# A change to a kernel

A Trainium2 kernel in raw Bass. Each change is traced through the code before it is run; then its result is given, and at the end why.

## The inputs

From the reference program:

~~~python
kernel_name = 'mk_vit_tower_cls_d1_tok_img1024_r4_96278c'
~~~

The reference program's inputs, by name, type and shape:

~~~text
x: float32 [64, 3, 96, 96]
cls_tok: float32 [1, 1, 256]
L0_tok_W_lin: float32 [256, 768]
L0_tok_b_lin: float32 [256]
L0_tok_class_token: float32 [1, 1, 256]
L0_tok_position_embeddings: float32 [1, 37, 256]
L0_attn_w_qkv: float32 [768, 256]
L0_attn_w_proj: float32 [256, 256]
L0_attn_b_proj: float32 [256]
L0_attn_w_dwc: float32 [256, 3]
L0_attn_b_dwc: float32 [256]
L0_ffn_gate_w: float32 [8, 256]
L0_ffn_gate_b: float32 [8]
L0_ffn_rms_w: float32 [8]
L0_ffn_w1: float32 [8, 256, 512]
L0_ffn_b1: float32 [8, 512]
L0_ffn_w2: float32 [8, 512, 256]
L0_ffn_b2: float32 [8, 256]
~~~

## The kernel

This version passes the check below. Parts that the changes do not touch are left out, as marked.

~~~python
from contextlib import ExitStack
import concourse.bass as bass
from concourse import mybir
F32 = mybir.dt.float32
F32R = mybir.dt.float32r
ALU = mybir.AluOpType
ACT = mybir.ActivationFunctionType
AX = mybir.AxisListType.X
IMAGES, CHAN, SIDE, PATCH = 64, 3, 96, 16
GRID = SIDE // PATCH
PATCHES = GRID * GRID
SEQ = PATCHES + 2
D = 256
KT = D // 128
PIX = CHAN * PATCH * PATCH
PKT = PIX // 128
# ... lines 17 to 22 stand in the diff
PTOK = IMG * PATCHES
TI = 3
TT = TI * SEQ
TILE0 = [0, 3, 5]
# ... lines 27 to 32 stand in the diff
LN_EPS = 1e-5
RMS_EPS = 1.1920928955078125e-07
GATE_SCALE = 2.0
NORM_EPS = 1e-6
GBUF = 2
SBUF_G = 3
# ... lines 39 to 60 stand in the diff
        b1_sb = sb("b1_sb", [128, MT])
        row_sb = sb("row_sb", [TT, D + 2 * EXPERTS])
        con_sb = sb("con_sb", [128, 128 + 128 + HPK + TI])
        ident = con_sb[:, 0:128]
        block_mask = con_sb[:, 128:256]
        head_mask = con_sb[:, 256:256 + HPK]
        img_mask = con_sb[0:TT, 256 + HPK:256 + HPK + TI]
# ... lines 68 to 75 left out
        b_proj = row_sb[:, 0:D]
        gate_b = row_sb[:, D:D + EXPERTS]
        rms_w = row_sb[:, D + EXPERTS:D + 2 * EXPERTS]
# ... lines 79 to 81 left out
        neg_half = sb("neg_half", [TT, NT])
        feat_h = sb("feat_h", [128, KT, IMG, SEQ])
        tok_hb = sb("tok_hb", [TT, NT, D])
        tok_a = sb("tok_a", [TT, NT, D])
        tok_b = sb("tok_b", [TT, NT, D])
# ... lines 87 to 92 stand in the diff
        g_lo = sb("g_lo", [128, SBUF_G, TOK], F32R)
        q_spread = sb("q_spread", [128, KT, NT, TI * TT])
        v_masked = sb("v_masked", [TT, 2, KT, KVW])
        kvx = sb("kvx", [128, PKT * PTOK])
        kv_sb = kvx[:, 0:2 * KT * TI * NUMW].rearrange("p (b k i n) -> p b k i n", b=2, k=KT, i=TI)
        x_sb = kvx[:, :].rearrange("p (k n) -> p k n", k=PKT)
        wide = sb("wide", [128, 2 * NT * D + GBUF * TOK])
        tok_h2c = wide[0:TT, 0:NT * D].rearrange("p (t d) -> p t d", t=NT)
        tok_h2n = wide[0:TT, NT * D:2 * NT * D].rearrange("p (t d) -> p t d", t=NT)
        gel = wide[:, 2 * NT * D:].rearrange("p (b n) -> p b n", b=GBUF)
        stage = wide[:, 0:STAGES * 512].rearrange("p (s n) -> p s n", s=STAGES)
# ... lines 104 to 106 left out
        var_e = sb("var_e", [TT, NT])
        rstd = sb("rstd", [TT, NT])
        k_sum = sb("k_sum", [TT, NT * HEADS])
        k_inv = sb("k_inv", [TT, NT * HEADS])
        z_inv = sb("z_inv", [TT, NT * HEADS])
# ... lines 112 to 118 stand in the diff
        ps_tok01 = ps_a[0:TT, 0:2, :].rearrange("p b n -> p (b n)")[:, 0:NT * D].rearrange("p (t d) -> p t d", t=NT)
        ps_tok23 = ps_a[0:TT, 2:4, :].rearrange("p b n -> p (b n)")[:, 0:NT * D].rearrange("p (t d) -> p t d", t=NT)
        ps_feat01 = ps_a[:, 0:2, 0:TOK]
        ps_feat23 = ps_a[:, 2:4, 0:TOK]
# ... lines 123 to 132 stand in the diff
        patch_ps = sem("patch_ps")
        h_feat = sem("h_feat")
        h_tok = sem("h_tok")
        stat1 = sem("stat1")
        rstd1 = sem("rstd1")
# ... lines 138 to 144 stand in the diff
        q_cube = sem("q_cube")
        kv_ps = sem("kv_ps")
        k_relu = sem("k_relu")
        k_sq = sem("k_sq")
        k_cube = sem("k_cube")
        k_total = sem("k_total")
        k_recip = sem("k_recip")
        k_norm = sem("k_norm")
        v_ready = sem("v_ready")
        kvp_ps = sem("kvp_ps")
        kvp_sb = sem("kvp_sb")
        num_ps = sem("num_ps")
        z_ready = sem("z_ready")
        o_tok = sem("o_tok")
# ... lines 159 to 164 stand in the diff
        rstd2 = sem("rstd2")
        xn2 = sem("xn2")
        x2_ps = sem("x2_ps")
        x2_f = sem("x2_f")
        logit_ps = sem("logit_ps")
        gate_v = sem("gate_v")
        gate_rms = sem("gate_rms")
# ... lines 172 to 174 left out
        h2_moved = sem("h2_moved")
# ... lines 176 to 182 left out
        out_sb = sem("out_sb")
        stored = sem("stored")
        GSTEPS = 15
# ... lines 186 to 191 stand in the diff
        def _(sp):
            sp.dma_start(x_sb, x_p[0]).then_inc(ld_x, 16)
            sp.dma_start(lin_sb[:, :, :], w_lin).then_inc(ld_lin, 16)
            sp.dma_start(vec_sb[:, :, :], vecs).then_inc(ld_small, 16)
# ... lines 196 to 208 stand in the diff
                sp.wait_ge(num_ps, (c + 1) * NT + NT)
                sp.dma_start(x_sb, x_p[c + 2]).then_inc(ld_x, 16)
            def store(c):
                sp.wait_ge(out_sb, c * NT + NT)
                sp.dma_start(out[c, 0:2 * TT, :].rearrange("(t p) d -> p t d", t=2),
                             tok_b[:, 0:2, :]).then_inc(stored, 16)
                sp.dma_start(out[c, 2 * TT:TOK, :], tok_b[3 * TT - TOK:TT, 2, :]).then_inc(stored, 16)
            with sp.Fori(0, CHUNKS - 2) as c:
# ... lines 217 to 222 left out
        def _(pe):
            def patch(p, mt):
                if mt == 0:
                    pe.wait_ge(ld_x, 16 * p + 16)
                for k in range(PKT):
                    mm = pe.matmul(ps_a[:, mt, 0:PTOK], lin_sb[:, k, mt * 128:mt * 128 + 128],
                                   x_sb[:, k, :], start=(k == 0), stop=(k == PKT - 1))
                mm.then_inc(patch_ps, 1)
            def to_tok(dst, src, done):
                for t in range(NT):
                    for k in range(KT):
                        mm = pe.transpose(dst[:, t, k * 128:k * 128 + 128], src[:, k, feat_toks[t]], ident)
                mm.then_inc(done, 1)
            def to_feat(dst, src, done):
                for t in range(NT):
                    for k in range(KT):
                        mm = pe.transpose(dst[:, k, feat_toks[t]], src[:, t, k * 128:k * 128 + 128],
                                          ident[0:TT, 0:TT])
                mm.then_inc(done, 1)
# ... lines 242 to 322 stand in the diff
                    pe.wait_ge(x2_lo_ok, c + 1)
                if m >= 2:
                    pe.wait_ge(gelu_ok, c * MT + m - 1)
                for k in range(KT):
                    mm = three_passes(ps_h[:, m % 2, 0:TOK], slice(k * 128, k * 128 + 128), m,
                                      x2_hi[:, k, :], x2_lo[:, k, :], k == 0, k == KT - 1)
                mm.then_inc(hid_ps, 1)
            def back(c, m):
                pe.wait_ge(g_lo_ok, c * MT + m + 1)
                for k in range(KT):
                    mm = three_passes(ps_y[:, k, 0:TOK], slice(256 + k * 128, 256 + k * 128 + 128), m,
                                      g_hi[:, m % SBUF_G, :], g_lo[:, m % SBUF_G, :], m == 0, m == MT - 1)
                mm.then_inc(y_part, 1)
            def body(c, with_attend, with_patch):
                for m in range(MT):
                    hidden(c, m)
                    if with_attend:
                        attend(c + 1, m)
# ... lines 341 to 367 stand in the diff
            body(CHUNKS - 1, False, False)
        @block.scalar
        def _(act):
# ... lines 371 to 382 stand in the diff
                            act.wait_ge(stored, 32 * c + 32)
# ... lines 384 to 410 stand in the diff
                    if m >= GBUF:
# ... lines 412 to 434 stand in the diff
            body(CHUNKS - 1, False)
        @block.vector
        def _(dve):
            def f32(ap):
                return ap.bitcast(F32)
            def layer_stats(a, src, stat):
                base = a * LSTEPS
                for t in range(NT):
                    dve.bn_stats(stats[:, t, :], src[:, t, :]).then_inc(stat, 1)
# ... lines 444 to 449 left out
                dve.tensor_scalar(ls[:, 4, :], ls[:, 2, :], 1.0 / D, LN_EPS, ALU.mult, ALU.add).then_inc(stat, 1)
                dve.tensor_scalar(mean[:, :], ls[:, 0, :], 0.5, None, ALU.mult).then_inc(stat, 1)
                dve.wait_ge(stat, base + NT + 6)
                dve.scalar_tensor_tensor(out=var_e[:, :], in0=ls[:, 3, :], scalar=0.25, in1=ls[:, 4, :],
                                         op0=ALU.mult, op1=ALU.add).then_inc(stat, 1)
            def normalise(a, src, done):
                for t in range(NT):
                    dve.tensor_scalar(tok_a[:, t, :], src[:, t, :], mean[:, t:t + 1], rstd[:, t:t + 1],
                                      ALU.subtract, ALU.mult).then_inc(done, 1)
# ... lines 459 to 529 stand in the diff
                        for k in range(KT):
                            dst = c_img[:, k, :, 1:SEQ] if side == 0 else c_img[:, k, :, 0:SEQ - 1]
                            src = o_img[:, k, :, 0:SEQ - 1] if side == 0 else o_img[:, k, :, 1:SEQ]
                            if side == 0:
                                dve.wait_ge(c_mid, a * KT + k + 1)
                            else:
# ... lines 536 to 556 stand in the diff
                    dve.tensor_reduce(gs[:, 0, :], lg[:, 1, :, :], AX, ALU.add).then_inc(gate_v, 1)
# ... lines 558 to 564 stand in the diff
                                      ALU.mult).then_inc(gate_v, 1)
                    dve.wait_ge(gate_v, a * GSTEPS + 5)
                    dve.tensor_tensor(lg[:, 4, :, :], lg[:, 3, :, :],
                                      rms_w.unsqueeze(1).to_broadcast([TT, NT, EXPERTS]), ALU.mult).then_inc(gate_v, 1)
                    dve.wait_ge(gate_v, a * GSTEPS + 6)
                    dve.tensor_reduce(gs[:, 3, :], lg[:, 4, :, :], AX, ALU.max).then_inc(gate_v, 1)
                    dve.wait_ge(gate_v, a * GSTEPS + 7)
# ... lines 572 to 577 stand in the diff
                dve.tensor_scalar(lg[:, 3, :, :], lg[:, 2, :, :], -1.0, 1.0, ALU.mult, ALU.add).then_inc(gate_v, 1)
                dve.wait_ge(gate_v, a * GSTEPS + 10)
                dve.reciprocal(lg[:, 4, :, :], lg[:, 3, :, :]).then_inc(gate_v, 1)
                dve.wait_ge(gate_v, a * GSTEPS + 11)
                dve.tensor_tensor(lg[:, 1, :, :], lg[:, 0, :, :], lg[:, 4, :, :], ALU.mult).then_inc(gate_v, 1)
                dve.wait_ge(gate_v, a * GSTEPS + 12)
                dve.tensor_reduce(gs[:, 4, :], lg[:, 1, :, :], AX, ALU.add).then_inc(gate_v, 1)
                dve.wait_ge(gate_v, a * GSTEPS + 13)
                dve.tensor_scalar(gs[:, 5, :], gs[:, 4, :], NORM_EPS, 1.0, ALU.mult, ALU.add).then_inc(gate_v, 1)
                dve.wait_ge(gate_v, a * GSTEPS + 14)
                dve.reciprocal(gate_n[:, :], gs[:, 5, :]).then_inc(gate_v, 1)
# ... lines 589 to 596 left out
            def add_position(p):
                for k in range(KT):
                    dve.wait_ge(patch_ps, p * KT + k + 1)
                    dve.tensor_tensor(feat_h[:, k, :, 2:SEQ],
                                      ps_a[:, k, 0:PTOK].rearrange("p (i s) -> p i s", i=IMG),
                                      pos_sb[:, k, :].unsqueeze(1).to_broadcast([128, IMG, PATCHES]),
                                      ALU.add).then_inc(h_feat, 1)
            def body(c, with_attend, with_patch):
                for m in range(MT):
                    dve.wait_ge(gelu_ok, c * MT + m + 1)
                    if m >= SBUF_G:
                        dve.wait_ge(y_part, c * MT + m - SBUF_G + 1)
                    dve.tensor_copy(g_hi[:, m % SBUF_G, :], gel[:, m % GBUF, :]).then_inc(g_hi_ok, 1)
# ... lines 610 to 627 stand in the diff
                dve.tensor_scalar(pos_sb[:, k, :], pos_raw[:, k, 1:SEQ - 1], blin_raw[:, k, :], None,
                                  ALU.add).then_inc(table, 1)
            for k in range(KT):
                dve.tensor_scalar(feat_h[:, k, :, 1], class_raw[:, k, :].to_broadcast([128, IMG]),
                                  pos_raw[:, k, 0:1], None, ALU.add).then_inc(table, 1)
            dve.tensor_copy(feat_h[:, 0, :, 0], cls_raw[:, 0, :].to_broadcast([128, IMG])).then_inc(table, 1)
            dve.tensor_copy(feat_h[:, 1, :, 0], cls_raw[:, 1, :].to_broadcast([128, IMG])).then_inc(table, 1)
            dve.tensor_scalar(w_mid[:, :], dwc[:, :, 1], 1.0, None, ALU.add).then_inc(table, 1)
            dve.tensor_reduce(b2_sum[:, :], b2_raw, AX, ALU.add).then_inc(table, 1)
            for b in range(2):
                for k in range(KT):
                    dve.tensor_copy(v_masked[:, b, k, TI * 128:KVW], img_mask).then_inc(table, 1)
            dve.wait_ge(table, TABLES)
# ... lines 641 to 653 stand in the diff
            body(CHUNKS - 2, True, False)
            body(CHUNKS - 1, False, False)
        @block.gpsimd
        def _(pool):
            pool.memset(q_spread[:, :, :, :], 0.0).then_inc(zeroed_p, 1)
            pool.memset(neg_half[:, :], -0.5).then_inc(zeroed_p, 1)
# ... lines 660 to 675 stand in the diff
    from concourse.bass_utils import run_bass_kernel_spmd
    g = {n: np.asarray(v) for n, v in inputs.items()}
    def rows_on_partitions(w):
        return w.reshape(-1, 128, w.shape[-1]).transpose(1, 0, 2)
    x = g["x"].reshape(CHUNKS, IMG, CHAN, GRID, PATCH, GRID, PATCH).transpose(0, 2, 4, 6, 1, 3, 5)
# ... lines 681 to 686 stand in the diff
                           g["L0_tok_b_lin"][:, None], g["L0_attn_w_dwc"], g["L0_attn_b_dwc"][:, None],
                           g["L0_ffn_b2"].T], axis=1)
    rows = np.concatenate([g["L0_attn_b_proj"], g["L0_ffn_gate_b"], g["L0_ffn_rms_w"]])
    heads = np.arange(128) // HD
    consts = np.concatenate([np.eye(128), heads[:, None] == heads[None, :],
                             heads[:, None] == np.arange(HPK)[None, :],
                             np.arange(128)[:, None] // SEQ == np.arange(TI)[None, :]], axis=1).astype(np.float32)
# ... lines 694 to 709 stand in the diff
    vit_block(nc, out=out.rearrange("(c i) s d -> c (i s) d", c=CHUNKS), **args)
    r = run_bass_kernel_spmd(nc, [sent], core_ids=[0])
    return r.results[0]["out"]
~~~

## The check

Each version is built for the chip and then run in the instruction-level simulator with its race detector on. The run must end, and the outputs must be finite and agree with the reference within bounds. A version can fail by a data race, a semaphore race, a deadlock, NaN or inf, wrong values, a read of memory that it has not written, or a refusal by the build. The simulator fills memory that was never written with NaN and refuses most reads of bytes that still belong to an earlier tile. The race detector takes semaphore waits and drains, with what follows from them, as order. Queue order serves between TensorE's matmuls and transposes, except in the row-tile case below; on another engine it does not order a compute instruction's write after an earlier compute instruction's read, whatever the distance. It also counts as data races, when nothing orders them, two engines on one PSUM bank and 32-partition quadrant, reads included; two matmuls from different row tiles of one tiling mode into one bank and quadrant; and two Pool instructions in which different Q7 cores both read or both write the same 16 partitions, the cores being counted from each operand's start partition. A wait on an engine's compute instruction covers its earlier compute instructions. Most reads of SBUF or PSUM bytes last written under another tensor's name are refused, padding included.

## Change 1, to the kernel above

~~~diff
--- before.py
+++ after.py
@@ -17,6 +17,8 @@
 HEADS, HD = 16, 16
 EXPERTS, HID = 8, 512
 MT = EXPERTS * HID // 128
+ATT_PIECES = 4
+PIECES = ATT_PIECES + MT
 CHUNKS = 8
 IMG = IMAGES // CHUNKS
 TOK = IMG * SEQ
@@ -27,6 +29,7 @@
 NT = len(TILE0)
 HPK = 128 // HD
 KVW = TI * 128 + TI
+DUP = 128
 KVE = 2 * NT * KT
 NUMW = 128 + HPK
 ATT_EPS = 1e-6
@@ -39,22 +42,22 @@
 LAG = 2
 STAGES = 4
 def kv_bank(j):
-    return j if j < 4 else j - 2
+    return (1, 0, 2, 1, 0, 2)[j]
 def spread(q, t):
     ap = q[:, :, t, :]
     (pitch, parts), (k_step, k_n), _ = ap.ap
     return bass.AP(ap.tensor, ap.offset, [[pitch, parts], [k_step, k_n], [TT + SEQ, TI], [1, SEQ]])
-def vit_block(nc, x_p, w_lin, w_qkv, w_proj, gate_w, w_ffn, vecs, b1, rows, consts, out):
+def vit_block(nc, x_p, w_lin, gate_w, w_pieces, vecs, b1, rows, consts, out):
     with ExitStack() as ctx:
         def sb(name, shape, dt=F32):
             return ctx.enter_context(nc.sbuf_tensor(name, shape, dt))
         def sem(name):
             return ctx.enter_context(nc.semaphore(name))
-        ffn_hi = sb("ffn_hi", [128, MT, 512], F32R)
-        ffn_lo = sb("ffn_lo", [128, MT, 512], F32R)
+        w_hi = sb("w_hi", [128, PIECES, 512], F32R)
+        w_lo = sb("w_lo", [128, PIECES, 512], F32R)
         lin_sb = sb("lin_sb", [128, PKT, D])
-        qkv_sb = sb("qkv_sb", [128, KT, 3 * D])
-        proj_sb = sb("proj_sb", [128, KT, D])
+        qkv = [w[:, 0:3, :].rearrange("p a n -> p (a n)").rearrange("p (k n) -> p k n", k=KT) for w in (w_hi, w_lo)]
+        proj = [w[:, 3, :].rearrange("p (k n) -> p k n", k=KT) for w in (w_hi, w_lo)]
         gate_sb = sb("gate_sb", [128, KT, 128])
         NV = SEQ - 1 + 1 + 1 + 1 + 3 + 1 + EXPERTS
         vec_sb = sb("vec_sb", [128, KT, NV])
@@ -87,6 +90,8 @@
         feat_1 = sb("feat_1", [128, KT, TOK])
         feat_2 = sb("feat_2", [128, KT, TOK])
         feat_3 = sb("feat_3", [128, KT, TOK])
+        att_hi = sb("att_hi", [128, KT, TOK], F32R)
+        att_lo = sb("att_lo", [128, KT, TOK], F32R)
         x2_hi = sb("x2_hi", [128, KT, TOK], F32R)
         x2_lo = sb("x2_lo", [128, KT, TOK], F32R)
         g_hi = sb("g_hi", [128, SBUF_G, TOK], F32R)
@@ -112,7 +117,6 @@
         lg = sb("lg", [TT, 5, NT, EXPERTS])
         gs = sb("gs", [TT, 8, NT])
         gate_n = sb("gate_n", [TT, NT])
-        gate_c = sb("gate_c", [TT, NT])
         ps_a = ctx.enter_context(nc.psum_tensor("ps_a", [128, 4, 512], F32))
         ps_h = ctx.enter_context(nc.psum_tensor("ps_h", [128, 2, 512], F32))
         ps_y = ctx.enter_context(nc.psum_tensor("ps_y", [128, KT, 512], F32))
@@ -123,10 +127,10 @@
         ld_small = sem("ld_small")
         ld_lin = sem("ld_lin")
         ld_x = sem("ld_x")
-        ld_att = sem("ld_att")
+        ld_gate = sem("ld_gate")
         ld_stage = [sem(f"ld_stage{s}") for s in range(STAGES)]
-        w_hi_done = sem("w_hi_done")
-        w_lo_done = sem("w_lo_done")
+        hi_done = [sem(f"hi_done{s}") for s in range(STAGES)]
+        slot_free = [sem(f"slot_free{s}") for s in range(STAGES)]
         table = sem("table")
         zeroed_p = sem("zeroed_p")
         zeroed = sem("zeroed")
@@ -138,7 +142,8 @@
         hb_ready = sem("hb_ready")
         xn1 = sem("xn1")
         x1_ps = sem("x1_ps")
-        x1_sb = sem("x1_sb")
+        x1_hi = sem("x1_hi")
+        x1_lo = sem("x1_lo")
         q_ps = sem("q_ps")
         q_relu = sem("q_relu")
         q_sq = sem("q_sq")
@@ -159,6 +164,8 @@
         o_ps = sem("o_ps")
         c_mid = sem("c_mid")
         c_add = sem("c_add")
+        c_hi = sem("c_hi")
+        c_lo = sem("c_lo")
         proj_ps = sem("proj_ps")
         h2_ready = sem("h2_ready")
         stat2 = sem("stat2")
@@ -186,6 +193,7 @@
         LSTEPS = NT + 7
         TABLES = KT + KT + 4 + 2 * KT
         SPLIT = 2
+        SPLIT_POOL = STAGES - 1
         feat_toks = [slice(SEQ * i, SEQ * i + TT) for i in TILE0]
         block = ctx.enter_context(nc.Block())
         @block.sync
@@ -196,13 +204,11 @@
             sp.dma_start(con_sb[:, :], consts).then_inc(ld_small, 16)
             sp.dma_start(row_sb[:, :], rows).then_inc(ld_small, 16)
             sp.dma_start(b1_sb[:, :], b1).then_inc(ld_small, 16)
-            sp.dma_start(qkv_sb[:, :, :], w_qkv).then_inc(ld_att, 16)
-            sp.dma_start(proj_sb[:, :, :], w_proj).then_inc(ld_att, 16)
-            sp.dma_start(gate_sb[:, :, :], gate_w).then_inc(ld_att, 16)
-            for m in range(MT):
+            for m in range(PIECES):
                 if m >= STAGES:
-                    sp.wait_ge(w_lo_done, m - STAGES + 1)
-                sp.dma_start(stage[:, m % STAGES, :], w_ffn[m]).then_inc(ld_stage[m % STAGES], 16)
+                    sp.wait_ge(slot_free[m % STAGES], m // STAGES)
+                sp.dma_start(stage[:, m % STAGES, :], w_pieces[m]).then_inc(ld_stage[m % STAGES], 16)
+            sp.dma_start(gate_sb[:, :, :], gate_w).then_inc(ld_gate, 16)
             sp.wait_ge(num_ps, NT)
             sp.dma_start(x_sb, x_p[1]).then_inc(ld_x, 16)
             def load_next(c):
@@ -242,81 +248,94 @@
             def kv_tiles(tiles):
                 for t in tiles:
                     for k in range(KT):
-                        mm = pe.matmul(ps_a[0:TT, 1 + t, :], feat_1[:, k, feat_toks[t]],
-                                       qkv_sb[:, k, D:3 * D], start=(k == 0), stop=(k == KT - 1))
+                        for n, (x, w) in enumerate(((att_hi, qkv[0]), (att_hi, qkv[1]), (att_lo, qkv[0]))):
+                            mm = pe.matmul(ps_a[0:TT, 1 + t, :], x[:, k, feat_toks[t]], w[:, k, D:3 * D],
+                                           start=(k == 0 and n == 0), stop=(k == KT - 1 and n == 2))
                     mm.then_inc(kv_ps, 1)
+            def q_features(mt):
+                cols = slice(mt * 128, mt * 128 + 128)
+                for k in range(KT):
+                    for n, (w, x) in enumerate(((qkv[0], att_hi), (qkv[1], att_hi), (qkv[0], att_lo))):
+                        mm = pe.matmul(ps_a[:, 0, 0:TOK], w[:, k, cols], x[:, k, :],
+                                       start=(k == 0 and n == 0), stop=(k == KT - 1 and n == 2))
+                mm.then_inc(q_ps, 1)
             def kv_product(a, j):
                 t, k = j // KT, j % KT
-                if k == 0 or j == 3:
-                    pe.wait_ge(v_ready, a * NT + (NT if j >= 3 else t + 1))
-                if j >= 4:
-                    pe.wait_ge(kvp_sb, a * KVE + 2 * (j - 2) + 2)
-                pe.matmul(ps_a[:, kv_bank(j), 0:KVW], tok_a[:, t, k * 128:k * 128 + 128],
-                          v_masked[:, t % 2, k, :], start=True, stop=True).then_inc(kvp_ps, 1)
+                c0 = DUP if t == NT - 1 else 0
+                if k == 0:
+                    pe.wait_ge(v_ready, a * NT + t + 1)
+                if j >= 3:
+                    pe.wait_ge(kvp_sb, a * KVE + 2 * (j - 3) + 2)
+                pe.matmul(ps_a[:, kv_bank(j), c0:KVW], tok_a[:, t, k * 128:k * 128 + 128],
+                          v_masked[:, t % 2, k, c0:KVW], start=True, stop=True).then_inc(kvp_ps, 1)
+            def numerators(a, t):
+                pe.wait_ge(kvp_sb, a * KVE + 2 * KT * (t + 1))
+                for k in range(KT):
+                    for i in range(TI):
+                        kv = kv_sb[:, 1, k, TI - 1, :] if t == NT - 1 and i == 0 else kv_sb[:, t % 2, k, i, :]
+                        mm = pe.matmul(ps_a[0:TT, 1 + t, k * 256:k * 256 + NUMW],
+                                       q_spread[:, k, t, i * TT:i * TT + TT], kv, start=(i == 0), stop=(i == TI - 1))
+                mm.then_inc(num_ps, 1)
             def attend(a, s):
                 if s == 0:
                     pe.wait_ge(h_feat, a * KT + KT)
                     to_tok(ps_tok01, feat_h[:, :, :, :].rearrange("p k i s -> p k (i s)"), h_tok)
-                if s == 3:
+                if s == 4:
                     pe.wait_ge(xn1, a * NT + NT)
                     to_feat(ps_feat23, tok_a, x1_ps)
-                if s == 5:
-                    pe.wait_ge(x1_sb, a + 1)
+                if s == 6:
+                    pe.wait_ge(x1_lo, a + 1)
                     pe.wait_ge(hb_ready, a + 1)
-                    for mt in range(KT):
-                        for k in range(KT):
-                            mm = pe.matmul(ps_a[:, mt, 0:TOK], qkv_sb[:, k, mt * 128:mt * 128 + 128],
-                                           feat_1[:, k, :], start=(k == 0), stop=(k == KT - 1))
-                    mm.then_inc(q_ps, 1)
+                    kv_tiles([0, 1])
                 if s == 7:
-                    pe.wait_ge(q_relu, a + 1)
-                    kv_tiles([0, 1])
-                if s == 8:
                     kv_tiles([2])
-                if s == 12:
+                    q_features(0)
+                if s == 9:
+                    pe.wait_ge(q_relu, a * KT + 1)
+                    q_features(1)
+                if s == 11:
                     pe.wait_ge(k_norm, a + 1)
                     kv_product(a, 0)
+                    pe.wait_ge(q_relu, a * KT + KT)
                     kv_product(a, 1)
+                if s == 12:
                     kv_product(a, 2)
+                if s == 13:
+                    kv_product(a, 3)
                 if s == 14:
-                    kv_product(a, 3)
+                    kv_product(a, 4)
+                    kv_product(a, 5)
                 if s == 15:
-                    kv_product(a, 4)
-                if s == 16:
-                    kv_product(a, 5)
-                if s in (16, 17, 18):
-                    t = s - 16
-                    pe.wait_ge(q_cube, a * NT + t + 1)
-                    pe.wait_ge(kvp_sb, a * KVE + 2 * KT * (t + 1))
-                    for k in range(KT):
-                        for i in range(TI):
-                            mm = pe.matmul(ps_a[0:TT, t, k * 256:k * 256 + NUMW],
-                                           q_spread[:, k, t, i * TT:i * TT + TT],
-                                           kv_sb[:, t % 2, k, i, :], start=(i == 0), stop=(i == TI - 1))
-                    mm.then_inc(num_ps, 1)
-                if s == 20:
+                    pe.wait_ge(q_cube, a * NT + NT)
+                    numerators(a, 0)
+                if s == 17:
+                    numerators(a, 1)
+                if s == 18:
+                    numerators(a, 2)
+                if s == 21:
                     pe.wait_ge(o_tok, a + 1)
                     to_feat(ps_feat23, tok_a, o_ps)
-                if s == 23:
-                    pe.wait_ge(c_add, a * 2 * KT + 2 * KT)
+                if s == 25:
+                    pe.wait_ge(c_lo, a + 1)
                     for t in range(NT):
                         for k in range(KT):
-                            mm = pe.matmul(ps_tok01[:, t, :], feat_1[:, k, feat_toks[t]], proj_sb[:, k, :],
-                                           start=(k == 0), stop=(k == KT - 1))
+                            for n, (x, w) in enumerate(((att_hi, proj[0]), (att_hi, proj[1]), (att_lo, proj[0]))):
+                                mm = pe.matmul(ps_tok01[:, t, :], x[:, k, feat_toks[t]], w[:, k, :],
+                                               start=(k == 0 and n == 0), stop=(k == KT - 1 and n == 2))
                     mm.then_inc(proj_ps, 1)
-                if s == 26:
+                if s == 29:
                     pe.wait_ge(xn2, a * NT + NT)
                     to_feat(ps_feat23, tok_a, x2_ps)
-                if s == 28:
+                if s == 31:
                     pe.wait_ge(x2_f, a + 1)
                     for t in range(NT):
                         for k in range(KT):
-                            mm = pe.matmul(ps_a[0:TT, 0, t * 128:t * 128 + 128], feat_2[:, k, feat_toks[t]],
+                            mm = pe.matmul(ps_a[0:TT, 3, t * 128:t * 128 + 128], feat_2[:, k, feat_toks[t]],
                                            gate_sb[:, k, :], start=(k == 0), stop=(k == KT - 1))
                     mm.then_inc(logit_ps, 1)
             def three_passes(dst, w_cols, m, hi, lo, first, last):
-                for n, (w, x) in enumerate(((ffn_hi, hi), (ffn_lo, hi), (ffn_hi, lo))):
-                    mm = pe.matmul(dst, w[:, m, w_cols], x, start=(first and n == 0), stop=(last and n == 2))
+                for n, (w, x) in enumerate(((w_hi, hi), (w_lo, hi), (w_hi, lo))):
+                    mm = pe.matmul(dst, w[:, ATT_PIECES + m, w_cols], x, start=(first and n == 0), stop=(last and n == 2))
                 return mm
             def hidden(c, m):
                 if m == 0:
@@ -341,27 +360,32 @@
                     if m >= LAG:
                         back(c, m - LAG)
                 if with_patch:
-                    pe.wait_ge(gate_v, (c + 1) * GSTEPS + 1)
                     patch(c + 2, 0)
                 for m in range(MT - LAG, MT):
                     back(c, m)
                 if with_patch:
                     patch(c + 2, 1)
                 pe.wait_ge(y_feat, c * KT + KT)
+                if with_attend:
+                    pe.wait_ge(gate_v, (c + 1) * GSTEPS + 1)
                 to_tok(ps_tok23, feat_1, y_tok)
             pe.wait_ge(ld_lin, 16)
             for mt in range(KT):
                 patch(0, mt)
-            pe.wait_ge(ld_att, 48)
             pe.wait_ge(table, TABLES)
             pe.wait_ge(zeroed, 1)
             pe.wait_ge(ld_small, 64)
             for s in range(MT):
+                if s == 6:
+                    for r in range(STAGES):
+                        pe.wait_ge(slot_free[r], 1)
+                if s == 31:
+                    pe.wait_ge(ld_gate, 16)
                 attend(0, s)
-            pe.wait_ge(gate_v, 1)
             for mt in range(KT):
                 patch(1, mt)
-            pe.wait_ge(w_lo_done, MT)
+            for r in range(STAGES):
+                pe.wait_ge(slot_free[r], PIECES // STAGES)
             with pe.Fori(0, CHUNKS - 2) as c:
                 body(c, True, True)
             body(CHUNKS - 2, True, False)
@@ -371,12 +395,9 @@
             def attend(a, s, c=None):
                 if s == 4:
                     act.wait_ge(x1_ps, a + 1)
-                    act.activation(feat_1[:, :, :], ps_feat23, ACT.Copy).then_inc(x1_sb, 1)
-                if s == 6:
-                    act.wait_ge(q_relu, a + 1)
-                    act.activation(feat_3[:, :, :], feat_2[:, :, :], ACT.Square).then_inc(q_sq, 1)
-                if s in (9, 10, 13):
-                    t = {9: 0, 10: 1, 13: 2}[s]
+                    act.activation(att_hi[:, :, :], ps_feat23, ACT.Copy).then_inc(x1_hi, 1)
+                if s in (8, 9, 12):
+                    t = {8: 0, 9: 1, 12: 2}[s]
                     if t == 0:
                         act.wait_ge(k_relu, a + 1)
                         if c is not None:
@@ -384,27 +405,32 @@
                         act.activation(tok_b[:, :, :], tok_a[:, :, :], ACT.Square).then_inc(k_sq, 1)
                     if t == 2:
                         act.wait_ge(kvp_ps, a * NT * KT + KT)
-                    for i in range(TI):
+                    for i in range(1 if t == NT - 1 else 0, TI):
                         v = act.activation(v_masked[:, t % 2, :, i * 128:i * 128 + 128],
                                            ps_a[0:TT, 1 + t, D:2 * D].rearrange("p (k e) -> p k e", k=KT),
                                            ACT.Copy, scale=img_mask[:, i:i + 1])
                     v.then_inc(v_ready, 1)
+                if s == 11:
+                    act.wait_ge(q_relu, a * KT + KT)
+                    act.activation(feat_3[:, :, :], feat_2[:, :, :], ACT.Square).then_inc(q_sq, 1)
                 if s == 21:
                     act.wait_ge(o_ps, a + 1)
                     for k in range(KT):
                         act.activation(feat_1[:, k, :], ps_a[:, 2 + k, 0:TOK], ACT.Identity,
                                        bias=b_dwc[:, k, :], scale=w_mid[:, k:k + 1]).then_inc(c_mid, 1)
-                if s == 27:
+                if s == 23:
+                    act.wait_ge(c_add, a * 2 * KT + 2 * KT)
+                    act.activation(att_hi[:, :, :], feat_1[:, :, :], ACT.Copy).then_inc(c_hi, 1)
+                if s == 30:
                     act.wait_ge(x2_ps, a + 1)
                     act.activation(feat_2[:, :, :], ps_feat23, ACT.Copy).then_inc(x2_f, 1)
-                if s == 31:
-                    act.wait_ge(gate_v, a * GSTEPS + 8)
+            def current(c, s):
+                if s == 3:
+                    act.wait_ge(h2_ready, c + 1)
+                    act.activation(tok_h2c, tok_h2n, ACT.Copy).then_inc(h2_moved, 1)
+                if s == 6:
+                    act.wait_ge(gate_v, c * GSTEPS + 8)
                     act.activation(lg[:, 2, :, :], lg[:, 1, :, :], ACT.Tanh, scale=GATE_SCALE / 2).then_inc(gate_t, 1)
-            def take_over(a):
-                act.wait_ge(h2_ready, a + 1)
-                act.activation(tok_h2c, tok_h2n, ACT.Copy).then_inc(h2_moved, 1)
-                act.wait_ge(gate_v, a * GSTEPS + GSTEPS)
-                act.activation(gate_c[:, :], gate_n[:, :], ACT.Copy).then_inc(h2_moved, 1)
             def body(c, with_attend):
                 for m in range(MT):
                     act.wait_ge(hid_ps, c * MT + m + 1)
@@ -412,23 +438,21 @@
                         act.wait_ge(g_lo_ok, c * MT + m - GBUF + 1)
                     act.activation(gel[:, m % GBUF, :], ps_h[:, m % 2, 0:TOK], ACT.Gelu,
                                    bias=b1_sb[:, m:m + 1]).then_inc(gelu_ok, 1)
+                    current(c, m)
                     if with_attend:
                         attend(c + 1, m, c)
                 act.wait_ge(y_part, c * MT + MT)
                 for k in range(KT):
                     act.activation(feat_1[:, k, :], ps_y[:, k, 0:TOK], ACT.Identity,
                                    bias=b2_sum[:, k:k + 1]).then_inc(y_feat, 1)
-                if with_attend:
-                    act.wait_ge(out_sb, c * NT + NT)
-                    take_over(c + 1)
             act.wait_ge(ld_small, 64)
             act.wait_ge(table, TABLES)
             for s in range(MT):
-                for m in range(SPLIT * s, min(SPLIT * s + SPLIT, MT)):
-                    act.wait_ge(ld_stage[m % STAGES], 16 * (m // STAGES) + 16)
-                    act.activation(ffn_hi[:, m, :], stage[:, m % STAGES, :], ACT.Copy).then_inc(w_hi_done, 1)
+                for m in range(SPLIT * s, min(SPLIT * s + SPLIT, PIECES)):
+                    r = m % STAGES
+                    act.wait_ge(ld_stage[r], 16 * (m // STAGES) + 16)
+                    act.activation(w_hi[:, m, :], stage[:, r, :], ACT.Copy).then_inc(hi_done[r], 1)
                 attend(0, s)
-            take_over(0)
             with act.Fori(0, CHUNKS - 2) as c:
                 body(c, True)
             body(CHUNKS - 2, True)
@@ -459,71 +483,80 @@
             def kv_evacuate(a, j):
                 t, k = j // KT, j % KT
                 dve.wait_ge(kvp_ps, a * NT * KT + j + 1)
+                first = 1 if t == NT - 1 else 0
                 if j == 2 * KT:
                     dve.wait_ge(num_ps, a * NT + 1)
                 ps = ps_a[:, kv_bank(j), 0:KVW]
-                dve.tensor_tensor(kv_sb[:, t % 2, k, :, 0:128],
-                                  ps[:, 0:TI * 128].rearrange("p (i e) -> p i e", i=TI),
-                                  block_mask.unsqueeze(1).to_broadcast([128, TI, 128]), ALU.mult).then_inc(kvp_sb, 1)
-                dve.scalar_tensor_tensor(out=kv_sb[:, t % 2, k, :, 128:NUMW],
-                                         in0=ps[:, TI * 128:TI * 128 + TI].unsqueeze(2).to_broadcast([128, TI, HPK]),
+                n = TI - first
+                dve.tensor_tensor(kv_sb[:, t % 2, k, first:TI, 0:128],
+                                  ps[:, first * 128:TI * 128].rearrange("p (i e) -> p i e", i=n),
+                                  block_mask.unsqueeze(1).to_broadcast([128, n, 128]), ALU.mult).then_inc(kvp_sb, 1)
+                dve.scalar_tensor_tensor(out=kv_sb[:, t % 2, k, first:TI, 128:NUMW],
+                                         in0=ps[:, TI * 128 + first:TI * 128 + TI].unsqueeze(2)
+                                         .to_broadcast([128, n, HPK]),
                                          scalar=ATT_EPS,
-                                         in1=head_mask.unsqueeze(1).to_broadcast([128, TI, HPK]),
+                                         in1=head_mask.unsqueeze(1).to_broadcast([128, n, HPK]),
                                          op0=ALU.add, op1=ALU.mult).then_inc(kvp_sb, 1)
             def attend(a, s):
                 heads = lambda ap: ap.rearrange("p t (h e) -> p (t h) e", e=HD)
-                if s == 1:
+                if s == 0:
                     dve.wait_ge(h_tok, a + 1)
                     layer_stats(a, ps_tok01, stat1)
-                    dve.tensor_tensor(tok_hb[:, :, :], ps_tok01,
-                                      b_proj.unsqueeze(1).to_broadcast([TT, NT, D]), ALU.add).then_inc(hb_ready, 1)
                 if s == 2:
                     dve.wait_ge(rstd1, a + 1)
                     normalise(a, ps_tok01, xn1)
-                if s == 6:
-                    dve.wait_ge(q_ps, a + 1)
-                    dve.tensor_scalar(feat_2[:, :, :], ps_feat01, 0.0, ATT_EPS, ALU.max, ALU.add).then_inc(q_relu, 1)
-                if s == 7:
+                if s == 4:
+                    dve.wait_ge(x1_hi, a + 1)
+                    dve.tensor_tensor(att_lo[:, :, :], ps_feat23, f32(att_hi[:, :, :]), ALU.subtract).then_inc(x1_lo, 1)
+                    dve.tensor_tensor(tok_hb[:, :, :], ps_tok01,
+                                      b_proj.unsqueeze(1).to_broadcast([TT, NT, D]), ALU.add).then_inc(hb_ready, 1)
+                if s == 8:
+                    dve.wait_ge(kv_ps, a * NT + NT)
+                    dve.tensor_scalar(tok_a[:, :, :], ps_a[0:TT, 1:4, 0:D], 0.0, ATT_EPS,
+                                      ALU.max, ALU.add).then_inc(k_relu, 1)
+                if s in (8, 10):
+                    k = 0 if s == 8 else 1
+                    dve.wait_ge(q_ps, a * KT + k + 1)
+                    dve.tensor_scalar(feat_2[:, k, :], ps_a[:, 0, 0:TOK], 0.0, ATT_EPS,
+                                      ALU.max, ALU.add).then_inc(q_relu, 1)
+                if s == 9:
+                    dve.wait_ge(k_sq, a + 1)
+                    dve.tensor_tensor(tok_b[:, :, :], tok_b[:, :, :], tok_a[:, :, :], ALU.mult).then_inc(k_cube, 1)
+                    dve.wait_ge(k_cube, a + 1)
+                    dve.tensor_reduce(k_sum[:, :], heads(tok_b[:, :, :]), AX, ALU.add).then_inc(k_total, 1)
+                if s == 10:
+                    dve.wait_ge(k_total, a + 1)
+                    dve.reciprocal(k_inv[:, :], k_sum[:, :]).then_inc(k_recip, 1)
+                    dve.wait_ge(k_recip, a + 1)
+                    dve.tensor_tensor(heads(tok_a[:, :, :]), heads(tok_b[:, :, :]),
+                                      k_inv[:, :].unsqueeze(2).to_broadcast([TT, NT * HEADS, HD]),
+                                      ALU.mult).then_inc(k_norm, 1)
+                if s == 12:
+                    kv_evacuate(a, 0)
+                    kv_evacuate(a, 1)
                     dve.wait_ge(q_sq, a + 1)
                     for t in range(NT):
                         dve.tensor_tensor(spread(q_spread, t),
                                           feat_3[:, :, feat_toks[t]].rearrange("p k (i s) -> p k i s", i=TI),
                                           feat_2[:, :, feat_toks[t]].rearrange("p k (i s) -> p k i s", i=TI),
                                           ALU.mult).then_inc(q_cube, 1)
-                if s == 9:
-                    dve.wait_ge(kv_ps, a * NT + NT)
-                    dve.tensor_scalar(tok_a[:, :, :], ps_a[0:TT, 1:4, 0:D], 0.0, ATT_EPS,
-                                      ALU.max, ALU.add).then_inc(k_relu, 1)
-                if s == 10:
-                    dve.wait_ge(k_sq, a + 1)
-                    dve.tensor_tensor(tok_b[:, :, :], tok_b[:, :, :], tok_a[:, :, :], ALU.mult).then_inc(k_cube, 1)
-                    dve.wait_ge(k_cube, a + 1)
-                    dve.tensor_reduce(k_sum[:, :], heads(tok_b[:, :, :]), AX, ALU.add).then_inc(k_total, 1)
-                if s == 11:
-                    dve.wait_ge(k_total, a + 1)
-                    dve.reciprocal(k_inv[:, :], k_sum[:, :]).then_inc(k_recip, 1)
-                    dve.wait_ge(k_recip, a + 1)
-                    dve.tensor_tensor(heads(tok_a[:, :, :]), heads(tok_b[:, :, :]),
-                                      k_inv[:, :].unsqueeze(2).to_broadcast([TT, NT * HEADS, HD]),
-                                      ALU.mult).then_inc(k_norm, 1)
                 if s == 13:
-                    for j in (0, 1, 2):
-                        kv_evacuate(a, j)
-                if s == 15:
+                    kv_evacuate(a, 2)
+                if s == 14:
                     kv_evacuate(a, 3)
-                if s == 17:
-                    for j in (4, 5):
-                        kv_evacuate(a, j)
+                if s == 16:
+                    kv_evacuate(a, 4)
+                    kv_evacuate(a, 5)
                 if s == 19:
                     dve.wait_ge(num_ps, a * NT + NT)
-                    halves = ps_a[0:TT, 0:NT, :].rearrange("p t (k n) -> p (t k) n", k=KT)
+                    halves = ps_a[0:TT, 1:4, :].rearrange("p t (k n) -> p (t k) n", k=KT)
                     z = z_inv[:, :].rearrange("p (g h) -> p g h", h=HPK)
                     dve.reciprocal(z, halves[:, :, 128:NUMW]).then_inc(z_ready, 1)
                     dve.wait_ge(z_ready, a + 1)
                     dve.tensor_tensor(tok_a[:, :, :].rearrange("p t (k h e) -> p (t k) h e", k=KT, e=HD),
                                       halves[:, :, 0:128].rearrange("p g (h e) -> p g h e", e=HD),
                                       z.unsqueeze(3).to_broadcast([TT, NT * KT, HPK, HD]), ALU.mult).then_inc(o_tok, 1)
-                if s == 21:
+                if s == 22:
                     o_img = ps_feat23.rearrange("p k (i s) -> p k i s", s=SEQ)
                     c_img = feat_1[:, :, :].rearrange("p k (i s) -> p k i s", s=SEQ)
                     for side in range(2):
@@ -536,21 +569,27 @@
                                 dve.wait_ge(c_add, a * 2 * KT + k + 1)
                             dve.scalar_tensor_tensor(out=dst, in0=src, scalar=dwc[:, k, 2 * side:2 * side + 1],
                                                      in1=dst, op0=ALU.mult, op1=ALU.add).then_inc(c_add, 1)
-                if s == 24:
+                if s == 23:
+                    dve.wait_ge(c_hi, a + 1)
+                    dve.tensor_tensor(att_lo[:, :, :], feat_1[:, :, :], f32(att_hi[:, :, :]),
+                                      ALU.subtract).then_inc(c_lo, 1)
+                if s == 26:
                     dve.wait_ge(proj_ps, a + 1)
-                    dve.wait_ge(h2_moved, 2 * a)
+                    dve.wait_ge(h2_moved, a)
                     dve.wait_ge(hb_ready, a + 1)
                     dve.tensor_tensor(tok_h2n, ps_tok01, tok_hb[:, :, :], ALU.add).then_inc(h2_ready, 1)
                     dve.wait_ge(h2_ready, a + 1)
                     layer_stats(a, tok_h2n, stat2)
-                if s == 25:
+                if s == 28:
                     dve.wait_ge(rstd2, a + 1)
                     normalise(a, tok_h2n, xn2)
-                if s == 29:
-                    dve.wait_ge(logit_ps, a + 1)
-                    logits = ps_a[0:TT, 0, 0:NT * 128].rearrange("p (t n) -> p t n", t=NT)[:, :, 0:EXPERTS]
-                    dve.tensor_tensor(lg[:, 0, :, :], logits,
-                                      gate_b.unsqueeze(1).to_broadcast([TT, NT, EXPERTS]), ALU.add).then_inc(gate_v, 1)
+            def add_gate_bias(a):
+                dve.wait_ge(logit_ps, a + 1)
+                logits = ps_a[0:TT, 3, 0:NT * 128].rearrange("p (t n) -> p t n", t=NT)[:, :, 0:EXPERTS]
+                dve.tensor_tensor(lg[:, 0, :, :], logits,
+                                  gate_b.unsqueeze(1).to_broadcast([TT, NT, EXPERTS]), ALU.add).then_inc(gate_v, 1)
+            def current(a, s):
+                if s == 1:
                     dve.wait_ge(gate_v, a * GSTEPS + 1)
                     dve.tensor_tensor(lg[:, 1, :, :], lg[:, 0, :, :], lg[:, 0, :, :], ALU.mult).then_inc(gate_v, 1)
                     dve.wait_ge(gate_v, a * GSTEPS + 2)
@@ -558,7 +597,7 @@
                     dve.wait_ge(gate_v, a * GSTEPS + 3)
                     dve.tensor_scalar(gs[:, 1, :], gs[:, 0, :], 1.0 / EXPERTS, RMS_EPS,
                                       ALU.mult, ALU.add).then_inc(gate_v, 1)
-                if s == 30:
+                if s == 5:
                     dve.wait_ge(gate_rms, a + 1)
                     dve.tensor_tensor(lg[:, 3, :, :], lg[:, 0, :, :],
                                       gs[:, 2, :].unsqueeze(2).to_broadcast([TT, NT, EXPERTS]),
@@ -572,6 +611,8 @@
                     dve.tensor_tensor(lg[:, 1, :, :], lg[:, 4, :, :],
                                       gs[:, 3, :].unsqueeze(2).to_broadcast([TT, NT, EXPERTS]),
                                       ALU.subtract).then_inc(gate_v, 1)
+                if s == 7:
+                    gate_end(a)
             def gate_end(a):
                 dve.wait_ge(gate_t, a + 1)
                 dve.tensor_scalar(lg[:, 0, :, :], lg[:, 2, :, :], 1.0, None, ALU.add).then_inc(gate_v, 1)
@@ -610,18 +651,20 @@
                     dve.wait_ge(g_hi_ok, c * MT + m + 1)
                     dve.tensor_tensor(g_lo[:, m % SBUF_G, :], gel[:, m % GBUF, :], f32(g_hi[:, m % SBUF_G, :]),
                                       ALU.subtract).then_inc(g_lo_ok, 1)
+                    current(c, m)
                     if with_attend:
                         attend(c + 1, m)
                 if with_attend:
                     split_input(c + 1, True)
-                    gate_end(c + 1)
+                    add_gate_bias(c + 1)
                 if with_patch:
                     add_position(c + 2)
                 dve.wait_ge(y_tok, c + 1)
-                dve.wait_ge(h2_moved, 2 * c + 2)
+                dve.wait_ge(h2_moved, c + 1)
+                dve.wait_ge(gate_v, c * GSTEPS + GSTEPS)
                 dve.wait_ge(stored, 32 * c + 32)
                 for t in range(NT):
-                    dve.scalar_tensor_tensor(out=tok_b[:, t, :], in0=ps_tok23[:, t, :], scalar=gate_c[:, t:t + 1],
+                    dve.scalar_tensor_tensor(out=tok_b[:, t, :], in0=ps_tok23[:, t, :], scalar=gate_n[:, t:t + 1],
                                              in1=tok_h2c[:, t, :], op0=ALU.mult, op1=ALU.add).then_inc(out_sb, 1)
             dve.wait_ge(ld_small, 64)
             for k in range(KT):
@@ -641,13 +684,17 @@
             dve.wait_ge(zeroed, 1)
             add_position(0)
             for s in range(MT):
-                for m in range(SPLIT * s, min(SPLIT * s + SPLIT, MT)):
-                    dve.wait_ge(w_hi_done, m + 1)
-                    dve.tensor_tensor(ffn_lo[:, m, :], stage[:, m % STAGES, :], f32(ffn_hi[:, m, :]),
-                                      ALU.subtract).then_inc(w_lo_done, 1)
+                for m in range(SPLIT * s, min(SPLIT * s + SPLIT, PIECES)):
+                    r = m % STAGES
+                    if r != SPLIT_POOL:
+                        dve.wait_ge(hi_done[r], m // STAGES + 1)
+                        dve.tensor_tensor(w_lo[:, m, :], stage[:, r, :], f32(w_hi[:, m, :]),
+                                          ALU.subtract).then_inc(slot_free[r], 1)
+                if s == 26:
+                    dve.wait_ge(slot_free[SPLIT_POOL], PIECES // STAGES)
                 attend(0, s)
             split_input(0, False)
-            gate_end(0)
+            add_gate_bias(0)
             add_position(1)
             with dve.Fori(0, CHUNKS - 2) as c:
                 body(c, True, True)
@@ -660,16 +707,32 @@
             pool.wait_ge(zeroed_p, 2)
             pool.sem_inc(zeroed, 1)
             pool.sem_inc(stored, 32)
-            def powers(a):
+            def power(dst, src, done):
+                pool.tensor_tensor(dst, src, neg_half[:, :], ALU.pow).then_inc(done, 1)
+            def split_lo(pieces):
+                for m in pieces:
+                    r = m % STAGES
+                    if r == SPLIT_POOL:
+                        pool.wait_ge(hi_done[r], m // STAGES + 1)
+                        pool.tensor_tensor(w_lo[:, m, :], stage[:, r, :], w_hi[:, m, :].bitcast(F32),
+                                           ALU.subtract).then_inc(slot_free[r], 1)
+            def norm1(a):
                 pool.wait_ge(stat1, a * LSTEPS + LSTEPS)
-                pool.tensor_tensor(rstd[:, :], var_e[:, :], neg_half[:, :], ALU.pow).then_inc(rstd1, 1)
+                power(rstd[:, :], var_e[:, :], rstd1)
+            def norm2(a):
                 pool.wait_ge(stat2, a * LSTEPS + LSTEPS)
-                pool.tensor_tensor(rstd[:, :], var_e[:, :], neg_half[:, :], ALU.pow).then_inc(rstd2, 1)
+                power(rstd[:, :], var_e[:, :], rstd2)
+            def gate(a):
                 pool.wait_ge(gate_v, a * GSTEPS + 4)
-                pool.tensor_tensor(gs[:, 2, :], gs[:, 1, :], neg_half[:, :], ALU.pow).then_inc(gate_rms, 1)
-            powers(0)
-            with pool.Fori(1, CHUNKS) as a:
-                powers(a)
+                power(gs[:, 2, :], gs[:, 1, :], gate_rms)
+            norm1(0)
+            split_lo(range(PIECES))
+            norm2(0)
+            with pool.Fori(0, CHUNKS - 1) as c:
+                norm1(c + 1)
+                gate(c)
+                norm2(c + 1)
+            gate(CHUNKS - 1)
 def kernel(**inputs):
     import numpy as np
     import concourse.bacc as bacc
@@ -681,6 +744,8 @@
     x = x.reshape(CHUNKS, PKT, 128, PTOK).transpose(0, 2, 1, 3)
     gate = np.zeros((D, 128), g["L0_ffn_gate_w"].dtype)
     gate[:, :EXPERTS] = g["L0_ffn_gate_w"].T
+    qkv = rows_on_partitions(g["L0_attn_w_qkv"].T).reshape(128, -1, 512).transpose(1, 0, 2)
+    proj = rows_on_partitions(g["L0_attn_w_proj"].T).reshape(128, -1, 512).transpose(1, 0, 2)
     w1 = g["L0_ffn_w1"].transpose(1, 0, 2).reshape(KT, 128, MT, 128).transpose(2, 1, 0, 3).reshape(MT, 128, D)
     w2 = g["L0_ffn_w2"].reshape(MT, 128, D)
     vecs = np.concatenate([g["L0_tok_position_embeddings"][0].T, g["L0_tok_class_token"][0].T, g["cls_tok"][0].T,
@@ -694,16 +759,14 @@
     sent = {
         "x_p": x,
         "w_lin": rows_on_partitions(g["L0_tok_W_lin"].T),
-        "w_qkv": rows_on_partitions(g["L0_attn_w_qkv"].T),
-        "w_proj": rows_on_partitions(g["L0_attn_w_proj"].T),
         "gate_w": rows_on_partitions(gate),
-        "w_ffn": np.concatenate([w1, w2], axis=2),
+        "w_pieces": np.concatenate([qkv, proj, np.concatenate([w1, w2], axis=2)]),
         "vecs": rows_on_partitions(vecs),
         "b1": g["L0_ffn_b1"].reshape(MT, 128).T,
         "rows": np.broadcast_to(rows, (TT, rows.size)),
         "consts": consts,
     }
-    nc = bacc.Bacc("TRN2", target_bir_lowering=False, num_devices=1)
+    nc = bacc.Bacc("TRN2", target_bir_lowering=False, num_devices=1, dynamic_dma_scratch_size=1024)
     sent = {n: np.ascontiguousarray(v) for n, v in sent.items()}
     args = {n: nc.dram_tensor(n, v.shape, mybir.dt.from_np(v.dtype), kind="ExternalInput").ap() for n, v in sent.items()}
     out = nc.dram_tensor("out", (IMAGES, SEQ, D), F32, kind="ExternalOutput").ap()
~~~

### Trace

**Step 1, the hunks in order.**
- Constants: `PIECES` = 4 + 32 = 36, `DUP` = 128.
- `kv_bank` becomes `(1, 0, 2, 1, 0, 2)`.
- `w_hi`/`w_lo` replace the FFN, qkv and proj tiles. `att_hi`/`att_lo` are added and `gate_c` is dropped.
- Semaphores: `ld_gate`, `hi_done[r]`, `slot_free[r]`, `x1_hi`/`x1_lo`, `c_hi`/`c_lo`.
- SP: 36 pieces pass through 4 stage slots, then the gate.
- PE: three-pass qkv and proj. q goes through bank 0 in two halves, kv products into banks 1,0,2,1,0,2, numerators into banks 1+t, logits into bank 3. The `gate_v` wait moves.
- ACT: `att_hi`, later steps, `current` in place of `take_over`.
- DVE: a new schedule, `add_gate_bias`, gate steps moved to the next body.
- Pool: splits slot 3; powers reordered.
- Host: `w_pieces`, scratch 1024.

**Step 2, space.** Values: IMG 8, SEQ 38, TOK 304, TT 114, NT 3, PKT 6, PTOK 288. Bytes per partition:
- w_hi+w_lo 147456, lin 6144, gate 1024, vec 416, b1 128, row 1088, con 1068, neg_half 12: 157336.
- feat_h 2432, tok_hb/a/b 9216, feat_1..3 7296, att 4864, x2 4864, g 7296: 193304.
- q_spread 8208, v_masked 6192, kvx 6912, wide 8576: 223192.
- Printed small tiles (lg 480, gs 96, k_sum/k_inv/z_inv 432, gate_n, var_e, rstd 36) bring about 224240; the unprinted stats tiles add a few hundred at most, judging by their indices.

With 1024 of scratch, 229376 − 1024 = 228352. It fits.

**Step 3, stage slots.** Do split and load deadlock? SP's m=4 waits `slot_free[0]` ≥ 1, which DVE gives at s=0. m=7 waits `slot_free[3]` ≥ 1 from Pool, which first needs `stat1` from DVE at s=0. ACT's `hi_done[3]` comes at s=1. PE waits for one of each at s=6. Final counts are 36/4 = 9 in every slot. No cycle appears.

Slots 1 and 2 lie under `tok_h2n` (columns 768..1535). DVE writes it at s=26. Its last stage read is at s=17, and its wait on its own `z_ready` at s=19 covers that read. `gel` shares slot 3; PE's wait for 9 on each slot precedes `hid_ps`. Closed.

**Step 4, operands.** `w_lo` on Pool has SBUF operands only, so the no-PSUM rule is kept. `att_lo` takes one PSUM and one SBUF input on VectorE, within the limit of one PSUM input that the Trainium skill's PSUM page gives. `qkv` views 1536 columns as 2×768, and `w[:, k, D:3 * D]` is 512 columns, one bank. `att_hi` is written by ACT and `att_lo` by DVE before `x1_lo`.

**Step 5, the removed ACT wait on `out_sb`.** Can ACT overwrite `tok_h2c` while DVE still reads it for chunk c−1? At m=3 ACT waits `g_lo_ok` ≥ 32c + 2, a DVE instruction of body c, later than those reads. `h2_moved` is now one per chunk: DVE waits for a at s=26 and for c+1 at the end. The counts agree.

**Step 6, gate chain.** Per chunk: `add_gate_bias` 1, `current` s=1 to 4, s=5 to 8, `gate_end` to 15. Pool's order is norm1(c+1), gate(c), norm2(c+1); DVE raises them at m=0, m=1, m=26. The last gate(7) serves body 7. `to_tok(ps_tok23...)` waits `gate_v` ≥ (c+1)·15+1, so the logits in bank 3 are read first. `split_input` is unseen; `feat_2` holds the same values, and nothing above rests on its source.

**Step 7, early banks.** s=4: ACT reads banks 2-3, then DVE after `x1_hi`. s=6: PE waits `x1_lo` and `hb_ready`, then writes banks 1 and 2; s=7 writes banks 3 and 0. DVE at s=8 reads K in banks 1-3, then q in bank 0. PE's second q half waits `q_relu` ≥ 2a+1. ACT reads V in bank 1 after `k_relu`. Each change of user has a wait.

**Step 8, kv products.** For a=0:
- j=0, bank 1: `v_ready` ≥ 1, so tile 0's V is read.
- j=1, bank 0: `q_relu` ≥ 2.
- j=2, bank 2: `v_ready` ≥ 2.
- j=3, bank 1: `kvp_sb` ≥ 2, evacuation 0 done.
- j=4, bank 0: `kvp_sb` ≥ 4 and `v_ready` ≥ 3.
- j=5, bank 2: `kvp_sb` ≥ 6, evacuation 2 done.

Tile 2's first image (5) is tile 1's last, so `kv_sb[:, 1, k, TI - 1, :]` is the right block, and `c0 = 128` skips the unwritten mask. Values close.

**Step 9, numerators against evacuations.** `numerators(a, 0)` at s=15 writes `ps_a[0:TT, 1 + t, ...]`, bank 1. Bank 1 was last filled by product 3, which DVE reads at s=14 in `kv_evacuate(a, 3)`, raising `kvp_sb` from 6 to 8. Does PE wait for 8?

The wait is `kvp_sb, a * KVE + 2 * KT * (t + 1)`: 4 for t=0. The strongest earlier one is product 5's, for 6. `q_cube` ≥ 3 is raised in DVE's s=12, ahead of evacuations 2 and 3. So the direct waits reach only evacuation 2.

Could something indirect cover evacuation 3? In the prologue, PE at s=15 has no other wait. In a body, `hidden(c, 15)` waits `gelu_ok` ≥ 32c+14, i.e. gelu 13, which itself waited for DVE's split of m=11. The last `back` before it is back(12), needing DVE's split of m=12. Both precede DVE's attend(14). ACT's `v_ready` ≥ 3 rests on `kvp_ps` ≥ 2 and on ACT's earlier waits, such as `q_relu` ≥ 2, all of them met ahead of evacuation 3. Nothing covers it.

So PE may write bank 1, partitions 0..113, while or before DVE reads product 3 from all 128 partitions of that bank. The column ranges 0:136 and 256:392 also overlap 0:387.

**Step 10, the other two.** `numerators(a, 1)` writes bank 2 after `kvp_sb` ≥ 8, while bank 2 holds product 5, read by evacuation 5 (counts 11, 12) at DVE's s=16. PE at s=17 has passed back(14), whose `g_lo_ok` is DVE's split of m=14, too early. The same fault again. `numerators(a, 2)` waits for 12 and bank 3 is free: sound. With the old map and numerators in bank t, a wait for 4 covered bank 0; the new map breaks that relation.

**Step 11, later steps.** `o_tok` precedes `to_feat` into banks 2-3. `c_hi` follows `c_add`, and `c_lo` precedes proj. `xn2` guards banks 2-3 at s=29. These hold.

**Step 12, weighing.** The build should succeed and no wait cycle was found. Already in chunk 0, PE's numerator write into bank 1 is unordered with DVE's read of product 3; bank 2 repeats it. The Trainium skill's PSUM page says two engines on one bank and quadrant collide even at disjoint addresses, and the detector goes by waits. Stale or overwritten products could also give wrong values, but the unordered pair exists on every schedule, so a data race is the forecast.

Verdict before the run: it fails with a data race (chance of passing: 5 in 100).

### Result

The version failed with a data race.

~~~text
PsumBankConflict: PSUM bank conflict (core 0): DVE READ(ps_a) and the earlier PE WRITE(ps_a) both use PSUM bank 1, partitions 0-31, and nothing orders them: the earlier instruction is PE instruction #64 and engine DVE is only synchronized with PE instructions through #58.
Prior Instruction I-261 :  PE Matmult out=[dt.float32@ps_a_set+768:[[2048, 114], [1, 136]]] in=[dt.float32@kvx_set+408:[[1728, 128], [1, 136]], dt.float32@q_spread_set+1026:[[2052, 128], [1, 114]]] start_tensor_calc=True stop_tensor_calc=False tile_size=(128, 128) tile_position=(0, 0) 
Current Instruction I-2732 : DVE TensorTensor wait:S[kvp_ps]>=4 out=[dt.float32@kvx_set+1224:[[1728, 128], [136, 3], [1, 128]]] in=[dt.float32@ps_a_set+512:[[2048, 128], [1, 384]], dt.float32@con_sb_set+128:[[267, 128], [0, 3], [1, 128]]] op=AluOpType.mult  update:S[kvp_sb]++1
~~~

## Trying a fix

Step 9 found this fault. The PE write at `ps_a` offset 768 is `numerators(a, 0)`, `k` = 1, bank 1; the DVE read waiting `kvp_ps` >= 4 is evacuation 3. Step 10 gives bank 2's twin. The waits must reach 8, 12, 12, not 4, 8, 12.

~~~diff
--- before.py
+++ after.py
@@ -270,5 +270,5 @@
                           v_masked[:, t % 2, k, c0:KVW], start=True, stop=True).then_inc(kvp_ps, 1)
             def numerators(a, t):
-                pe.wait_ge(kvp_sb, a * KVE + 2 * KT * (t + 1))
+                pe.wait_ge(kvp_sb, a * KVE + min(2 * KT * (t + 2), KVE))
                 for k in range(KT):
                     for i in range(TI):
~~~

A wait for 8 follows evacuation 3, the last reader of bank 1; 12 follows evacuation 5, the last of bank 2. The risk is a cycle: evacuations 4 and 5 wait for `num_ps`, but only the first numerators, which need evacuation 3 alone. Products 4 and 5 are issued at s=14, and evacuation 5 at s=16 precedes the wait at s=17. No cycle appears. A fault hidden in later steps or left-out lines remains possible, but a pass is likelier. Chance of passing: 84 in 100.

The patched version passed the check.

The pass confirms that no wait cycle or further fault shows in the check, though the patched version was not run on a chip. The patch cures the fault. It gives up the overlap of numerators 0 and 1 with the evacuations of their banks.

## Why change 1 failed

The rule is that of the Trainium skill's PSUM page: a TensorE write and a VectorE read in one bank and quadrant at the same time raise `PSUM_COLLISION`, and the reader mostly gets wrong data. A chip could meet this fault. In the reported pair columns 256 to 383 overlap besides, so DVE can also read numerators in place of product 3. Before the change numerators went to bank t and products to banks 0, 1, 2, 3, 2, 3, so the same counts 4, 8 and 12 covered each bank's last evacuation.

The trace in hindsight. Step 9 decided it. Step 1's "later steps" for ACT is not true of its V copies, which move one step earlier, from 9, 10 and 13 to 8, 9 and 12. Step 2 has one false number: "k_sum/k_inv/z_inv 432". Each holds NT * HEADS = 48 floats, 192 bytes, so 576 together, and "about 224240" becomes 224380. The sum still leaves about 3,800 bytes for tiles not printed; their size was a guess, and the build settled it. Step 6 says that nothing above it rests on the source of the unseen `split_input`, yet the logits' move to bank 3 is safe only if it does not read that bank unordered with them; the printed code does not show this, and only the passing run speaks for it. Step 8's "unwritten mask" is wrong: the skipped columns of `v_masked[:, 0, k, 0:128]` hold tile 0's first image, which ACT does not rewrite for tile 2. Step 10's second fault, `numerators(a, 1)` writing bank 2 before evacuation 5, is absent from the patched version, which waits for 12; no run showed that fault by itself.

To carry over. When a change remaps which PSUM bank a product or a result uses, find for each access the last earlier access by every other engine to that bank and quadrant, and check that a wait, direct or through other waits, covers its completion.
